# A change to a kernel

A Trainium2 kernel in raw Bass. Each change is traced through the code before it is run; then its result is given, and at the end why.

## The inputs

From the reference program:

~~~python
kernel_name = 'mk_vit_tower_d2_tok_img256_r4_b7e58d'
~~~

The reference program's inputs, by name, type and shape:

~~~text
x: float32 [8, 3, 128, 128]
L0_tok_Wp: float32 [768, 64]
L0_tok_bp: float32 [64]
L0_tok_W1: float32 [2, 64]
L0_tok_b1: float32 [64]
L0_tok_W2: float32 [64, 64]
L0_tok_b2: float32 [64]
L0_attn_gamma: float32 [64]
L0_attn_beta: float32 [64]
L0_attn_Wq: float32 [64, 256]
L0_attn_Wk: float32 [64, 256]
L0_attn_Wv: float32 [64, 256]
L0_attn_Wg: float32 [64, 256]
L0_attn_bg: float32 [256]
L0_attn_Wo: float32 [256, 64]
L0_attn_bo: float32 [64]
L0_ffn_Wr: float32 [64, 64]
L0_ffn_br: float32 [64]
L0_ffn_W1: float32 [64, 64, 128]
L0_ffn_b1: float32 [64, 128]
L0_ffn_W2: float32 [64, 128, 64]
L0_ffn_b2: float32 [64, 64]
L1_attn_W1: float32 [64, 64]
L1_attn_W2: float32 [64, 64]
L1_attn_bias: float32 [64]
L1_attn_memory_weights: float32 [41, 64]
L1_ffn_route_id: int32 [64]
L1_ffn_Wi: float32 [128, 64]
L1_ffn_bi: float32 [128]
L1_ffn_Wr: float32 [2, 16, 128, 128]
L1_ffn_br: float32 [2, 16, 128]
L1_ffn_Ws: float32 [2, 1, 128, 128]
L1_ffn_bs: float32 [2, 1, 128]
L1_ffn_Wo: float32 [64, 128]
L1_ffn_bo: float32 [64]
~~~

## The kernel

This version passes the check below. Parts that the changes do not touch are left out, as marked.

~~~python
from contextlib import ExitStack
import concourse.bass as bass
from concourse import mybir
F32 = mybir.dt.float32
F32R = mybir.dt.float32r
I32 = mybir.dt.int32
U32 = mybir.dt.uint32
ALU = mybir.AluOpType
ACT = mybir.ActivationFunctionType
AX = mybir.AxisListType
P = 128
B, CH, IMG, PATCH = 8, 3, 128, 16
NP = IMG // PATCH
T = NP * NP
N = B * T
J = N // P
TJ = T // J
D = 64
HEADS, HC = 8, 32
E, HID = 64, 128
TAPS = 40
PAIRS = TAPS // 2 + 1
NL, NE = 2, 16
EPS = 1e-5
SCALE = 1.0 / (HC ** 0.5) / (T ** 0.5)
KP = CH * PATCH
EARLY = dict(ident=(P, P), fold=(P, D), grid=(3, N), pos_w1=(3, D), pos_w2=(D + 2, D), gamma=(P, 1), beta=(P, 1),
             bg=(P, HEADS), expert_no=(P, E), off_head=(D, D), part_no=(P, 1), bo_row=(P, D))
LATE = dict(route=(P, T), wr=(D + 1, E), b1_t=(HID, E), b2e=(E, D), w2c=(P, D), mw_t=(P, PAIRS + 1), w1c=(D, D),
# ... lines 30 to 35 stand in the diff
            return ctx.enter_context(nc.sbuf_tensor(name, shape, dt))
        def sem(name):
            return ctx.enter_context(nc.semaphore(name))
        bank = [ctx.enter_context(nc.psum_tensor(f"bank{i}", [P, 512], F32)) for i in range(8)]
        early = sb("early", [P, sum(c for _, c in EARLY.values())])
        late = sb("late", [P, sum(c for _, c in LATE.values())])
        def part(tile, table, name):
            at = 0
            for n, (rows, cols) in table.items():
                if n == name:
                    return tile[0:rows, at:at + cols]
                at += cols
        ident = part(early, EARLY, "ident")
        fold = part(early, EARLY, "fold")
        grid = part(early, EARLY, "grid")
# ... lines 51 to 57 left out
        part_no = part(early, EARLY, "part_no")[0:NE]
        bo_row = part(early, EARLY, "bo_row")
        route = part(late, LATE, "route").bitcast(I32)
        wr = part(late, LATE, "wr")
        b1_t = part(late, LATE, "b1_t")
        b2e = part(late, LATE, "b2e")
        w2c = part(late, LATE, "w2c")
        mw_t = part(late, LATE, "mw_t")
        w1c = part(late, LATE, "w1c")
        bias_row = part(late, LATE, "bias_row")
        wi_t = part(late, LATE, "wi_t")
        bi = part(late, LATE, "bi")
        bs = part(late, LATE, "bs")
        ws = part(late, LATE, "ws")
        br = part(late, LATE, "br").rearrange("e (l o) -> e l o", l=NL)
        wo2_t = part(late, LATE, "wo2_t")
        bo2_row = part(late, LATE, "bo2_row")
        wide = sb("wide", [P, 8 * N])
        patches = wide[:, 0:KB * N].rearrange("p (k n) -> p k n", k=KB)
        wp = sb("wp", [P, KB, D])
# ... lines 78 to 89 stand in the diff
        mean_var = sb("mean_var", [P, J, 2])
        var_arg = sb("var_arg", [P, J])
        rstd = sb("rstd", [P, J])
        minus_half = sb("minus_half", [P, J])
        xn = sb("xn", [P, J, 2, D])
        mn_t = sb("mn_t", [P, 2, P])
        neg_bg = sb("neg_bg", [P, HEADS])
        w_qkvg = sb("w_qkvg", [P, 4, HEADS, D])
        q4 = room[:, 0 * N:2 * N].rearrange("p (l h b) -> p l h b", l=TJ, h=HEADS)
        k4 = room[:, 2 * N:4 * N].rearrange("p (l h b) -> p l h b", l=TJ, h=HEADS)
        v4 = room[:, 4 * N:6 * N].rearrange("p (l h b) -> p l h b", l=TJ, h=HEADS)
        gexp = sb("gexp", [P, HEADS, TJ, B])
        g4 = sb("g4", [P, HEADS, TJ, B])
        vt = room[0:D, 6 * N:10 * N].rearrange("p (l c) -> p l c", l=TJ)
# ... lines 104 to 107 left out
        sm_sum = sb("sm_sum", [D, 1])
        sm_rec = sb("sm_rec", [D, 1])
# ... lines 110 to 118 stand in the diff
        w1_hl = sb("w1_hl", [P, E, HID], F32R)
        w2e = sb("w2e", [HID, E, D])
        logits = sb("logits", [P, J, E])
# ... lines 122 to 124 left out
        gap = sb("gap", [P, J])
        gap_exp = sb("gap_exp", [P, J])
        gate_sum = sb("gate_sum", [P, J])
        gate = sb("gate", [P, 2, J])
# ... lines 129 to 140 stand in the diff
        w_total = sb("w_total", [D, D])
        xp = sb("xp", [P, B + N])
        total = sb("total", [D, B])
# ... lines 144 to 150 stand in the diff
        hm = wide[:, 0:4 * N].rearrange("p (u n) -> p u n", u=4)
        dma = {n: sem("dma_" + n) for n in ("early", "late", "wp", "qkvg", "wo", "w2e", "wr_t", "out")}
        dma_x = [sem(f"dma_x{k}") for k in range(KB // 2)]
        dma_w1 = [sem(f"dma_w1_{k}") for k in range(8)]
        zeroed = sem("zeroed")
        pool_step = sem("pool_step")
        dve_step = sem("dve_step")
# ... lines 158 to 165 left out
        x_norm = sem("x_norm")
        x1_turned = sem("x1_turned")
        mn_a = sem("mn_a")
# ... lines 169 to 175 stand in the diff
        vt_dve = sem("vt_dve")
        sm_bias_ready = sem("sm_bias_ready")
        sm_exp_ready = sem("sm_exp_ready")
        att_ready = sem("att_ready")
        att_turned = sem("att_turned")
# ... lines 181 to 196 stand in the diff
        comb_ready = sem("comb_ready")
        c_turned = sem("c_turned")
# ... lines 199 to 210 stand in the diff
        xp_low = sem("xp_low")
        total_ready = sem("total_ready")
# ... lines 213 to 215 left out
        t4_made = sem("t4_made")
        x4_turned = sem("x4_turned")
        x4_kept = sem("x4_kept")
        mask_ready = sem("mask_ready")
        ffn_made = sem("ffn_made")
        ffn_relu = sem("ffn_relu")
        hm_ready = sem("hm_ready")
# ... lines 223 to 230 stand in the diff
            sp.dma_start(wp[:, :, :], I["wp"]).then_inc(dma["wp"], 16)
            for k in range(KB // 2):
                sp.dma_start(patches[:, 2 * k:2 * k + 2, :], I["patches"][:, 2 * k:2 * k + 2, :]).then_inc(dma_x[k], 16)
            sp.dma_start(w_qkvg[:, :, :, :], I["qkvg"]).then_inc(dma["qkvg"], 16)
            def load_w1(k):
                if k >= 4:
                    sp.wait_ge(w1_split, k - 3)
                for r in range(2):
                    sp.dma_start(w1_raw[r * D:(r + 1) * D, (k % 4) * 8:(k % 4 + 1) * 8, :],
# ... lines 240 to 242 left out
            sp.dma_start(wo_diag[:, :, :], I["wo_diag"]).then_inc(dma["wo"], 16)
            sp.dma_start(late[:, :], I["late"]).then_inc(dma["late"], 16)
# ... lines 245 to 250 stand in the diff
            sp.wait_ge(dma["out"], 16)
        @block.gpsimd
        def _(pool):
            steps = [0]
            def kept(ins):
                steps[0] += 1
                ins.then_inc(pool_step, 1)
                pool.wait_ge(pool_step, steps[0])
            filled = [0]
            def fill(tile, value):
                filled[0] += 1
                nc.gpsimd.memset(tile, value).then_inc(zeroed, 1)
                pool.wait_ge(zeroed, filled[0])
            fill(pos_hid[D:D + 2, :], 1.0)
            fill(minus_half[:, :], -0.5)
            fill(x2_one[D:D + 1, :], 1.0)
            fill(xp[D:P, 0:B], 0.0)
            def inverse_root(n):
# ... lines 269 to 280 stand in the diff
                pool.wait_ge(dma_w1[k], 32)
                kept(nc.gpsimd.tensor_scalar(w1_hl[:, es, :], w1_raw[:, raw, :], 1.0, 0.0, ALU.mult, ALU.add))
                nc.gpsimd.tensor_tensor(w1_hl[D:P, es, :], w1_raw[D:P, raw, :], w1_hl[D:P, es, :].bitcast(F32),
# ... lines 284 to 290 stand in the diff
                                         w2c.unsqueeze(1).to_broadcast([P, PAIRS, D]), ALU.mult))
            kept(nc.gpsimd.tensor_copy(wc[0:D, 0, :], w1c))
            nc.gpsimd.tensor_tensor(w_total[:, :], mw_t[0:D, PAIRS:PAIRS + 1].to_broadcast([D, D]), w2c[0:D],
                                    ALU.mult).then_inc(wc_ready, 1)
            pool.wait_ge(wc_ready, 1)
            for k in range(8):
# ... lines 297 to 305 stand in the diff
            act.dma_start(early[:, :], I["early"]).then_inc(dma["early"], 16)
            act.wait_ge(pos_made, 1)
            A(pos_hid[0:D, :], bank[3][0:D, :], ACT.Relu).then_inc(pos_relu, 1)
            act.wait_ge(emb_made, 1)
# ... lines 310 to 355 stand in the diff
            A(half[:, :], bank[2][:, :], ACT.Copy).then_inc(conv_kept, 1)
            act.wait_ge(x4_turned, 1)
            A(x4_t[:, :], bank[5][0:D, :], ACT.Copy).then_inc(x4_kept, 1)
            act.wait_ge(ffn_made, 1)
            A(hf[:, 0, :], bank[6][:, :], ACT.Relu, bias=bi[:, 0:1]).then_inc(ffn_relu, 1)
            for l in range(NL):
                act.wait_ge(hm_used, (l + 1) * NE)
                A(hf[:, l + 1, :], bank[(7, 0)[l]][:, :], ACT.Relu, bias=bs[:, l:l + 1]).then_inc(ffn_relu, 1)
        @block.vector
        def _(dve):
            V = nc.vector
            steps = [0]
            def count(ins):
                steps[0] += 1
                ins.then_inc(dve_step, 1)
            def settle():
                dve.wait_ge(dve_step, steps[0])
# ... lines 373 to 378 stand in the diff
                settle()
                for j in range(J):
                    count(V.bn_aggr(mean_var[:, j, :], stats[:, j, :]))
                settle()
                V.tensor_scalar(var_arg[:, :], mean_var[:, :, 1], scale, shift, ALU.mult, ALU.add).then_inc(var_ready, 1)
                dve.wait_ge(rstd_ready, n + 1)
                for j in range(J):
                    for k in range(2 if n in (1, 2) else 1):
                        ins = V.tensor_scalar(dst[:, j, k, :] if n else dst[:, j // 2, j % 2, :], src[:, j, :], mean_var[:, j, 0:1], rstd[:, j:j + 1],
                                              ALU.subtract, ALU.mult)
                        if j < J - 1 or (k == 0 and n in (1, 2)):
                            count(ins)
# ... lines 391 to 418 stand in the diff
            for k in (1, 3):
                dve.wait_ge(vt_made, k + 1)
# ... lines 421 to 447 stand in the diff
            V.tensor_tensor(gap[:, :], top8[:, :, 1], top8[:, :, 0], ALU.subtract).then_inc(gap_ready, 1)
            for j in range(J):
                count(V.max_index(top_i[:, j, :], top8[:, j, :], logits[:, j, :]))
            settle()
            kept(V.tensor_copy(top_f[:, :, :], top_i[:, :, 0:2]))
            dve.wait_ge(gap_exp_ready, 1)
            kept(V.tensor_scalar(gate_sum[:, :], gap_exp[:, :], 1.0, None, ALU.add))
            kept(V.reciprocal(gate[:, 0, :], gate_sum[:, :]))
            kept(V.tensor_tensor(gate[:, 1, :], gate[:, 0, :], gap_exp[:, :], ALU.mult))
            for j in range(J):
                for k, dst in enumerate((comb1, comb2)):
                    count(V.tensor_scalar(dst[:, j, :], expert_no, top_f[:, j, k:k + 1], gate[:, k, j:j + 1], ALU.is_equal, ALU.mult))
# ... lines 460 to 495 stand in the diff
                    n = l * NE + e
                    if n >= 4:
# ... lines 498 to 505 stand in the diff
            pe.wait_ge(dma["early"], 16)
            mm(bank[3][0:D, :], pos_w1, grid, start=True, stop=True).then_inc(pos_made, 1)
            pe.wait_ge(dma["wp"], 16)
            for k in range(KB):
                if k % 2 == 0:
                    pe.wait_ge(dma_x[k // 2], 16)
                r = k % 2
                last = mm(bank[0][r * D:(r + 1) * D, :], wp[:, k, :], patches[:, k, :], start=(k < 2), stop=(k >= KB - 2))
            last.then_inc(emb_made, 1)
            pe.wait_ge(pos_relu, 1)
            pe.wait_ge(zeroed, 1)
            pe.wait_ge(emb_kept, 1)
            for j in range(J):
                dst = bank[2][:, j * D:(j + 1) * D]
                mm(dst, pos_hid[:, j * P:(j + 1) * P], pos_w2, start=True, stop=False)
                last = mm(dst, emb_half[:, j * P:(j + 1) * P], fold, start=False, stop=True)
            last.then_inc(tok_made, 1)
            pe.wait_ge(x_norm, 1)
            for q in range(2):
                last = nc.tensor.transpose(bank[4][:, q * P:(q + 1) * P], xn[:, q, :, :].rearrange("p r d -> p (r d)"), ident)
# ... lines 526 to 546 stand in the diff
                if l % 4 == 3:
                    last.then_inc(vt_made, 1)
            pe.wait_ge(att_ready, 1)
            nc.tensor.transpose(bank[0][0:D, D:2 * D], att[:, :], ident[0:D, 0:D]).then_inc(att_turned, 1)
# ... lines 551 to 619 stand in the diff
            last.then_inc(x3_turned, 1)
            pe.wait_ge(wc_ready, 1)
            pe.wait_ge(xp_top, 1)
            pe.wait_ge(xp_low, 1)
            for i in range(PAIRS):
                r, lag = i % 2, 2 * i * B
                k = P if i < PAIRS - 1 else D
                if i == 1:
                    pe.wait_ge(total_ready, 1)
                    mm(bank[2][D:P, :].rearrange("p (t b) -> p t b", b=B), w_total[:, :],
# ... lines 630 to 637 stand in the diff
            last.then_inc(x4_turned, 1)
            pe.wait_ge(x4_kept, 1)
            mm(bank[6][:, :], wi_t, x4_t[:, :], start=True, stop=True).then_inc(ffn_made, 1)
            pe.wait_ge(dma["wr_t"], 16)
            pe.wait_ge(ws_kept, 1)
            pe.wait_ge(mask_ready, 1)
            for l in range(NL):
                acc = bank[(7, 0)[l]][:, :]
                mm(acc, br[:, l, :], mask_t[:, :], start=True, stop=False)
                pe.wait_ge(ffn_relu, l + 1)
                mm(acc, ws_t[:, l, :], hf[:, l, :], start=False, stop=False)
                for e in range(NE):
                    n = l * NE + e
# ... lines 651 to 659 stand in the diff
    wide = np.zeros((P, sum(c for _, c in names.values())), np.float32)
    at = 0
    for name, (r, c) in names.items():
        wide[0:r, at:at + c] = rows[name]
        at += c
    return wide
def laid_out(x, w):
    import numpy as np
    def twice(a):
        return np.concatenate([a, a])
    def every_row(a, r=P):
        return np.broadcast_to(a.reshape(1, -1), (r, a.size))
    head = np.arange(D) // B
    t = np.arange(N) // B
    last = np.float32(NP - 1)
# ... lines 675 to 690 left out
    taps = np.zeros((PAIRS + 1, 2, D), np.float32)
    taps[0:PAIRS - 1] = mw[0:TAPS].reshape(PAIRS - 1, 2, D)
    taps[PAIRS - 1, 0] = mw[TAPS]
    taps[PAIRS, :] = mw[0]
    c["mw_t"] = taps.reshape(PAIRS + 1, P).T
    c["w1c"] = w["L1_attn_W1"]
    c["bias_row"] = every_row(w["L1_attn_bias"])
# ... lines 698 to 700 left out
    c["ws"] = w["L1_ffn_Ws"][:, 0].transpose(2, 0, 1).reshape(HID, NL * HID)
    c["br"] = w["L1_ffn_br"].transpose(1, 0, 2).reshape(NE, NL * HID)
    c["wo2_t"] = w["L1_ffn_Wo"].T
    c["bo2_row"] = every_row(w["L1_ffn_bo"])
    qkvg = np.zeros((2, D, 4, HEADS, 2, HC), np.float32)
# ... lines 706 to 719 stand in the diff
    import numpy as _np
# ... lines 721 to 734 left out
~~~

## The check

Each version is built for the chip and then run in the instruction-level simulator with its race detector on. The run must end, and the outputs must be finite and agree with the reference within bounds. A version can fail by a data race, a semaphore race, a deadlock, NaN or inf, wrong values, a read of memory that it has not written, or a refusal by the build. The simulator fills memory that was never written with NaN and refuses most reads of bytes that still belong to an earlier tile. The race detector takes semaphore waits and drains, with what follows from them, as order. Queue order serves between TensorE's matmuls and transposes, except in the row-tile case below; on another engine it does not order a compute instruction's write after an earlier compute instruction's read, whatever the distance. It also counts as data races, when nothing orders them, two engines on one PSUM bank and 32-partition quadrant, reads included; two matmuls from different row tiles of one tiling mode into one bank and quadrant; and two Pool instructions in which different Q7 cores both read or both write the same 16 partitions, the cores being counted from each operand's start partition. A wait on an engine's compute instruction covers its earlier compute instructions. Most reads of SBUF or PSUM bytes last written under another tensor's name are refused, padding included.

## Change 1, to the kernel above

~~~diff
--- before.py
+++ after.py
@@ -30,6 +30,19 @@
             bias_row=(P, D), wi_t=(D, HID), bi=(HID, 1), bs=(HID, NL), ws=(HID, NL * HID), br=(NE, NL * HID),
             wo2_t=(HID, D), bo2_row=(P, D))
 KB = CH * PATCH * PATCH // P
+PAIR_BANKS = (3, 5, 6, 7)
+GATE_STEP = 4
+FIRST_GATED = 4
+PEELED = 4
+def gate_order():
+    order, done = [], 0
+    for i in range(E // 2):
+        want = 0 if i < FIRST_GATED else 1 if i == FIRST_GATED else 2
+        pairs = list(range(done, min(done + want, i)))
+        order.append(pairs)
+        done += len(pairs)
+    return order
+GATE_ORDER = gate_order()
 def build_tower(nc, I, out):
     with ExitStack() as ctx:
         def sb(name, shape, dt=F32):
@@ -78,12 +91,9 @@
         pos_hid = sb("pos_hid", [D + 2, N])
         room = sb("room", [P, 5 * TJ * D])
         emb_half = room[:, 9 * N:10 * N]
-        h0 = sb("h0", [P, J, D])
         h0b = sb("h0b", [P, J, D])
         h1 = sb("h1", [P, J, D])
-        h2 = sb("h2", [P, J, D])
         h2b = sb("h2b", [P, J, D])
-        h3 = sb("h3", [P, J, D])
         h3b = sb("h3b", [P, J, D])
         h4 = sb("h4", [P, J, D])
         stats = sb("stats", [P, J, 6])
@@ -110,9 +120,7 @@
         att = sb("att", [D, D])
         att_t = sb("att_t", [D, D])
         o4 = gexp
-        wo_diag = sb("wo_diag", [P, HEADS, P])
-        wo_out = sb("wo_out", [P, 2, P])
-        x2_t = room[:, 8 * N:9 * N]
+        wo_diag = sb("wo_diag", [P, HEADS, J * D])
         x2_one = sb("x2_one", [D + 1, N])
         x_ab = sb("x_ab", [P, 2, N], F32R)
         w1_raw = sb("w1_raw", [P, E // 2, HID])
@@ -129,12 +137,13 @@
         comb1 = sb("comb1", [P, J, E])
         comb2 = sb("comb2", [P, J, E])
         comb = sb("comb", [P, J, 2, E])
-        c_t = room[:, 9 * N:10 * N]
+        gates_sb = room[:, 0:2 * N].rearrange("p (i n) -> p i n", i=2)
+        c_t = room[0:D, 9 * N:10 * N]
         c_high = sb("c_high", [P, N], F32R)
         c_hl = sb("c_hl", [P, N], F32R)
-        fold_r = sb("fold_r", [P, D], F32R)
+        pick = sb("pick", [P, E, D], F32R)
         hb = wide[:, 0:4 * N].rearrange("p (u n) -> p u n", u=4)
-        hg = wide[:, 4 * N:8 * N].rearrange("p (u n) -> p u n", u=4)
+        prod = wide[:, 4 * N:8 * N].rearrange("p (i n) -> p i n", i=4)
         half = sb("half", [P, N])
         mw_rel = sb("mw_rel", [P, PAIRS])
         wc = sb("wc", [P, PAIRS, D])
@@ -144,7 +153,7 @@
         route_f = sb("route_f", [P, NP, B])
         route_x = sb("route_x", [P, N])
         mask_t = sb("mask_t", [NE, N])
-        wr_t = sb("wr_t", [HID, NL * NE, HID])
+        wr_t = w1_raw
         ws_t = sb("ws_t", [HID, NL, HID])
         x4_t = room[0:D, 8 * N:9 * N]
         hf = wide[:, 4 * N:7 * N].rearrange("p (l n) -> p l n", l=NL + 1)
@@ -169,7 +178,6 @@
         mn_b = sem("mn_b")
         proj_made = sem("proj_made")
         proj_act = sem("proj_act")
-        proj_dve = sem("proj_dve")
         score_made = sem("score_made")
         vt_made = sem("vt_made")
         vt_act = sem("vt_act")
@@ -181,16 +189,12 @@
         att_t_ready = sem("att_t_ready")
         o_made = sem("o_made")
         o_gated = sem("o_gated")
-        wo_made = sem("wo_made")
-        wo_act = sem("wo_act")
-        wo_dve = sem("wo_dve")
-        t2_made = sem("t2_made")
+        h1_made = sem("h1_made")
         x2_turned = sem("x2_turned")
         x2_kept = sem("x2_kept")
         x_split = sem("x_split")
         x_high = sem("x_high")
         ws_kept = sem("ws_kept")
-        fold_ready = sem("fold_ready")
         logit_made = sem("logit_made")
         gap_ready = sem("gap_ready")
         gap_exp_ready = sem("gap_exp_ready")
@@ -199,12 +203,15 @@
         c_kept = sem("c_kept")
         c_split = sem("c_split")
         w1_split = sem("w1_split")
-        c_spread = sem("c_spread")
         h_made = sem("h_made")
         h_relu = sem("h_relu")
-        h_gated = sem("h_gated")
-        h_used = sem("h_used")
-        moe_kept = sem("moe_kept")
+        out_made = sem("out_made")
+        gate_made = sem("gate_made")
+        gate_kept = sem("gate_kept")
+        prod_ready = sem("prod_ready")
+        acc_ready = sem("acc_ready")
+        pick_ready = sem("pick_ready")
+        logits_kept = sem("logits_kept")
         t3_made = sem("t3_made")
         x3_turned = sem("x3_turned")
         xp_top = sem("xp_top")
@@ -223,8 +230,8 @@
         hm_used = sem("hm_used")
         t5_made = sem("t5_made")
         h4_ready = sem("h4_ready")
-        h_res = sem("h_res")
-        h_resb = sem("h_resb")
+        h_kept = sem("h_kept")
+        h1_kept = sem("h1_kept")
         block = ctx.enter_context(nc.Block())
         @block.sync
         def _(sp):
@@ -245,6 +252,7 @@
             sp.dma_start(w2e[:, :, :], I["w2e"]).then_inc(dma["w2e"], 16)
             for k in range(4, 8):
                 load_w1(k)
+            sp.wait_ge(w1_split, 8)
             sp.dma_start(wr_t[:, :, :], I["wr_t"]).then_inc(dma["wr_t"], 16)
             sp.wait_ge(h4_ready, 1)
             sp.dma_start(out, h4[:, :, :]).then_inc(dma["out"], 16)
@@ -269,12 +277,6 @@
                 pool.wait_ge(var_ready, n + 1)
                 nc.gpsimd.tensor_tensor(rstd[:, :], var_arg[:, :], minus_half[:, :], ALU.pow).then_inc(rstd_ready, 1)
                 pool.wait_ge(rstd_ready, n + 1)
-            def with_bias(n, res, bias, load, dst):
-                pool.wait_ge(load, 16)
-                pool.wait_ge(h_res, n + 1)
-                nc.gpsimd.tensor_tensor(dst[:, :, :], res[:, :, :], bias[:, :].unsqueeze(1).to_broadcast([P, J, D]),
-                                        ALU.add).then_inc(h_resb, 1)
-                pool.wait_ge(h_resb, max(1, n))
             def split_w1(k):
                 es = slice(k * E // 8, (k + 1) * E // 8)
                 raw = slice((k % 4) * 8, (k % 4 + 1) * 8)
@@ -284,7 +286,6 @@
                                         ALU.subtract).then_inc(w1_split, 1)
                 pool.wait_ge(w1_split, k + 1)
             inverse_root(0)
-            with_bias(0, h0, bo_row, dma["early"], h0b)
             pool.wait_ge(dma["late"], 16)
             kept(nc.gpsimd.tensor_tensor(mw_rel[:, :], mw_t[:, 0:PAIRS], mw_t[:, PAIRS:PAIRS + 1].to_broadcast([P, PAIRS]), ALU.subtract))
             kept(nc.gpsimd.tensor_tensor(wc[:, :, :], mw_rel[:, :].unsqueeze(2).to_broadcast([P, PAIRS, D]),
@@ -297,9 +298,7 @@
                 split_w1(k)
             inverse_root(1)
             inverse_root(2)
-            with_bias(2, h2, bias_row, dma["late"], h2b)
             inverse_root(3)
-            with_bias(3, h3, bo2_row, dma["late"], h3b)
         @block.scalar
         def _(act):
             A = nc.scalar.activation
@@ -310,46 +309,58 @@
             A(emb_half[:, :], bank[0][:, :], ACT.Copy).then_inc(emb_kept, 1)
             act.wait_ge(x1_turned, 1)
             A(mn_t[:, :, :].rearrange("p q n -> p (q n)"), bank[4][:, 0:2 * P], ACT.Identity, bias=beta, scale=gamma).then_inc(mn_a, 1)
-            for m, dst in enumerate((q4, k4, v4)):
-                act.wait_ge(proj_made, 2 * m + 1)
-                A(dst[:, :, 0:4, :].rearrange("p l h b -> p h l b"), bank[2 * m][:, :].rearrange("p (h l b) -> p h l b", h=4, b=B),
-                  ACT.Copy).then_inc(proj_act, 1)
             act.wait_ge(x_norm, 1)
             for h in range(HEADS):
-                act.wait_ge(proj_made, 7 + h // 4)
+                act.wait_ge(proj_made, 1 + h // 4)
                 A(gexp[:, h, :, :].rearrange("p l b -> p (l b)"), bank[6 + h // 4][:, (h % 4) * P:(h % 4 + 1) * P], ACT.Exp,
                   bias=neg_bg[:, h:h + 1], scale=-1.0).then_inc(proj_act, 1)
+            for m, dst in enumerate((q4, k4, v4)):
+                for r in range(2):
+                    act.wait_ge(proj_made, 3 + 2 * m + r)
+                    A(dst[:, :, 4 * r:4 * r + 4, :].rearrange("p l h b -> p h l b"),
+                      bank[2 * m + r][:, :].rearrange("p (h l b) -> p h l b", h=4, b=B), ACT.Copy).then_inc(proj_act, 1)
             act.wait_ge(sm_bias_ready, 1)
             A(sm_exp[:, :], sm[:, :], ACT.Exp, bias=sm_bias[:, 0:1], scale=SCALE, accum_out=sm_sum[:, 0:1]).then_inc(sm_exp_ready, 1)
             for k in (0, 2):
                 act.wait_ge(vt_made, k + 1)
                 A(vt[:, 4 * k:4 * k + 4, :].rearrange("p l c -> p (l c)"), bank[1 + k][0:D, :], ACT.Copy).then_inc(vt_act, 1)
-            act.wait_ge(wo_made, 1)
-            A(wo_out[:, 0, :], bank[0][:, 0:P], ACT.Copy).then_inc(wo_act, 1)
+            for k in range(4):
+                es = slice(k * E // 4, (k + 1) * E // 4)
+                A(pick[:, es, :], fold[:, es].unsqueeze(2).to_broadcast([P, E // 4, D]), ACT.Copy).then_inc(pick_ready, 1)
+            act.wait_ge(h1_made, 1)
+            A(h1[:, :, :].rearrange("p j d -> p (j d)"), bank[3][:, 0:J * D], ACT.Copy).then_inc(h1_kept, 1)
             act.wait_ge(x2_turned, 1)
-            A(x2_t[:, :], bank[4][:, :], ACT.Copy).then_inc(x2_kept, 1)
-            act.wait_ge(x2_kept, 1)
-            A(x2_one[0:D, :], x2_t[0:D, :], ACT.Copy).then_inc(x2_kept, 1)
-            A(x_ab[0:D, 0, :], x2_t[0:D, :], ACT.Copy).then_inc(x_high, 1)
-            act.wait_ge(gap_ready, 1)
-            A(gap_exp[:, :], gap[:, :], ACT.Exp).then_inc(gap_exp_ready, 1)
-            act.wait_ge(c_turned, 1)
-            A(c_t[:, :], bank[1][:, :], ACT.Copy).then_inc(c_kept, 1)
-            act.wait_ge(c_kept, 1)
-            A(c_hl[0:D, :], c_t[0:D, :], ACT.Copy).then_inc(c_split, 1)
+            A(x2_one[0:D, :], bank[4][0:D, :], ACT.Copy).then_inc(x2_kept, 1)
+            A(x_ab[0:D, 0, :], bank[4][0:D, :], ACT.Copy).then_inc(x_high, 1)
             act.wait_ge(dma["late"], 16)
-            def relu(e, u, first):
+            def relu(e, u, pairs_out):
                 act.wait_ge(h_made, e + 1)
+                if pairs_out is not None:
+                    act.wait_ge(out_made, pairs_out)
+                A(hb[:, u, :], bank[(0, 2)[u % 2]][:, :], ACT.Relu, bias=b1_t[:, bass.ds(e, 1)]).then_inc(h_relu, 1)
+            def keep_gates(i, u, first=False):
+                act.wait_ge(gate_made, i + 1)
                 if not first:
-                    act.wait_ge(h_gated, e - 3)
-                A(hb[:, u, :], bank[(0, 2)[u % 2]][:, :], ACT.Relu, bias=b1_t[:, bass.ds(e, 1)]).then_inc(h_relu, 1)
-            for u in range(4):
-                relu(u, u, True)
-            with act.Fori(1, E // 4) as g:
+                    act.wait_ge(prod_ready, i - 1)
+                A(gates_sb[:, u, :], bank[1][:, :], ACT.Copy).then_inc(gate_kept, 1)
+            for i, gate_pairs in enumerate(GATE_ORDER[0:2 * PEELED]):
+                for e in (2 * i, 2 * i + 1):
+                    if e == GATE_STEP:
+                        act.wait_ge(gap_ready, 1)
+                        A(gap_exp[:, :], gap[:, :], ACT.Exp).then_inc(gap_exp_ready, 1)
+                    if e == 2 * FIRST_GATED + 1:
+                        act.wait_ge(c_turned, 1)
+                        A(c_hl[0:D, :], bank[1][0:D, :], ACT.Copy).then_inc(c_split, 1)
+                        A(c_t[:, :], bank[1][0:D, :], ACT.Copy).then_inc(c_kept, 1)
+                    relu(e, e % 4, i - 1 if e >= 4 else None)
+                for p in gate_pairs:
+                    keep_gates(p, p % 2, p < 2)
+            with act.Fori(PEELED, E // 4) as g:
                 for u in range(4):
-                    relu(g * 4 + u, u, False)
-            act.wait_ge(h_used, E // 2)
-            A(half[:, :], bank[4][:, :], ACT.Copy).then_inc(moe_kept, 1)
+                    relu(g * 4 + u, u, g * 2 + (u // 2 - 1))
+                    if u % 2 == 1:
+                        keep_gates(g * 2 + (u // 2 - 1), 1 - u // 2)
+            keep_gates(E // 2 - 1, 1)
             act.wait_ge(x3_turned, 1)
             A(xp[0:D, 0:N], bank[1][0:D, :], ACT.Copy).then_inc(xp_top, 1)
             act.wait_ge(conv_made, 1)
@@ -373,6 +384,10 @@
             def kept(ins):
                 count(ins)
                 settle()
+            def res(b):
+                return bank[b][:, 0:J * D].rearrange("p (j d) -> p j d", j=J)
+            def keep(n, b, bias, dst):
+                V.tensor_tensor(dst[:, :, :], res(b), bias.unsqueeze(1).to_broadcast([P, J, D]), ALU.add).then_inc(h_kept, 1)
             def layer_norm(n, src, dst, scale, shift):
                 for j in range(J):
                     count(V.bn_stats(stats[:, j, :], src[:, j, :]))
@@ -391,28 +406,16 @@
                 ins.then_inc(x_norm, 1)
             dve.wait_ge(dma["early"], 16)
             kept(V.tensor_scalar(neg_bg[:, :], bg, -1.0, None, ALU.mult))
-            V.tensor_copy(fold_r[:, :], fold).then_inc(fold_ready, 1)
             dve.wait_ge(tok_made, 1)
-            V.tensor_copy(h0[:, :, :], bank[2][:, 0:J * D].rearrange("p (j d) -> p j d", j=J)).then_inc(h_res, 1)
-            dve.wait_ge(h_res, 1)
-            layer_norm(0, h0, xn, 1.0 + EPS, EPS * EPS)
-            dve.wait_ge(dma["late"], 16)
-            kept(V.tensor_copy(route_f[:, :, :], route.rearrange("p (b y) -> p y b", b=B)))
-            kept(V.tensor_copy(route_x[:, :].rearrange("p (y x b) -> p y x b", y=NP, b=B),
-                               route_f[:, :, :].unsqueeze(2).to_broadcast([P, NP, NP, B])))
-            V.tensor_scalar(mask_t[:, :], route_x[0:NE, :], part_no, None, ALU.is_equal).then_inc(mask_ready, 1)
-            V.tensor_tensor(ws_t[:, :, :], ws.rearrange("p (l o) -> p l o", l=NL), ident.unsqueeze(1).to_broadcast([P, NL, P]),
-                            ALU.add).then_inc(ws_kept, 1)
-            for m, dst in enumerate((q4, k4, v4)):
-                dve.wait_ge(proj_made, 2 * m + 2)
-                V.tensor_copy(dst[:, :, 4:8, :].rearrange("p l h b -> p h l b"),
-                              bank[2 * m + 1][:, :].rearrange("p (h l b) -> p h l b", h=4, b=B)).then_inc(proj_dve, 1)
+            layer_norm(0, res(2), xn, 1.0 + EPS, EPS * EPS)
+            keep(0, 2, bo_row, h0b)
+            dve.wait_ge(proj_act, HEADS)
+            kept(V.tensor_scalar(gexp[:, :, :, :], gexp[:, :, :, :], 1.0, None, ALU.add))
+            count(V.reciprocal(g4[:, :, :, :], gexp[:, :, :, :]))
             dve.wait_ge(score_made, 1)
             kept(V.tensor_tensor(sm[:, :], bank[0][0:D, 0:D], off_head, ALU.add))
             kept(V.tensor_reduce(sm_max[:, :], sm[:, :], AX.X, ALU.max))
             V.tensor_scalar(sm_bias[:, :], sm_max[:, :], -SCALE, None, ALU.mult).then_inc(sm_bias_ready, 1)
-            dve.wait_ge(proj_act, 3 + HEADS)
-            kept(V.tensor_scalar(gexp[:, :, :, :], gexp[:, :, :, :], 1.0, None, ALU.add))
             dve.wait_ge(sm_exp_ready, 1)
             kept(V.reciprocal(sm_rec[:, :], sm_sum[:, :]))
             V.tensor_scalar(att[:, :], sm_exp[:, :], sm_rec[:, 0:1], None, ALU.mult).then_inc(att_ready, 1)
@@ -421,27 +424,23 @@
                 V.tensor_copy(vt[:, 4 * k:4 * k + 4, :].rearrange("p l c -> p (l c)"), bank[1 + k][0:D, :]).then_inc(vt_dve, 1)
             dve.wait_ge(att_turned, 1)
             V.tensor_copy(att_t[:, :], bank[0][0:D, D:2 * D]).then_inc(att_t_ready, 1)
-            kept(V.reciprocal(g4[:, :, :, :], gexp[:, :, :, :]))
             for k in range(2):
                 dve.wait_ge(o_made, k + 1)
                 ls = slice(8 * k, 8 * k + 8)
                 V.tensor_tensor(o4[:, :, ls, :], bank[(7, 1)[k]][:, :].rearrange("p (l h b) -> p h l b", h=HEADS, b=B),
                                 g4[:, :, ls, :], ALU.mult).then_inc(o_gated, 1)
-            dve.wait_ge(wo_made, 2)
-            V.tensor_copy(wo_out[:, 1, :], bank[2][:, 0:P]).then_inc(wo_dve, 1)
-            dve.wait_ge(t2_made, 1)
-            dve.wait_ge(h_resb, 1)
-            V.tensor_tensor(h1[:, :, :], bank[3][:, 0:J * D].rearrange("p (j d) -> p j d", j=J), h0b[:, :, :], ALU.add).then_inc(h_res, 1)
-            dve.wait_ge(h_res, 2)
+            dve.wait_ge(h1_made, 1)
             dve.wait_ge(x1_turned, 1)
-            layer_norm(1, h1, xn, 1.0, EPS)
+            layer_norm(1, res(3), xn, 1.0, EPS)
+            dve.wait_ge(x2_turned, 1)
+            kept(V.tensor_copy(x_ab[D:P, 1, :], bank[4][D:P, :]))
+            V.tensor_tensor(x_ab[D:P, 0, :], bank[4][D:P, :], x_ab[D:P, 1, :].bitcast(F32), ALU.subtract).then_inc(x_split, 1)
             dve.wait_ge(x2_kept, 1)
-            kept(V.tensor_copy(x_ab[D:P, 1, :], x2_t[D:P, :]))
-            V.tensor_tensor(x_ab[D:P, 0, :], x2_t[D:P, :], x_ab[D:P, 1, :].bitcast(F32), ALU.subtract).then_inc(x_split, 1)
             dve.wait_ge(x_high, 1)
-            V.tensor_tensor(x_ab[0:D, 1, :], x2_t[0:D, :], x_ab[0:D, 0, :].bitcast(F32), ALU.subtract).then_inc(x_split, 1)
+            V.tensor_tensor(x_ab[0:D, 1, :], x2_one[0:D, :], x_ab[0:D, 0, :].bitcast(F32), ALU.subtract).then_inc(x_split, 1)
             dve.wait_ge(logit_made, 1)
-            kept(V.tensor_copy(logits[:, :, :], bank[7][:, 0:J * E].rearrange("p (j e) -> p j e", j=J)))
+            V.tensor_copy(logits[:, :, :], bank[7][:, 0:J * E].rearrange("p (j e) -> p j e", j=J)).then_inc(logits_kept, 1)
+            dve.wait_ge(logits_kept, 1)
             for j in range(J):
                 count(V.max(top8[:, j, :], logits[:, j, :]))
             settle()
@@ -460,36 +459,45 @@
             settle()
             for k in range(2):
                 V.tensor_tensor(comb[:, :, k, :], comb1[:, :, :], comb2[:, :, :], ALU.add).then_inc(comb_ready, 1)
-            dve.wait_ge(c_kept, 1)
-            kept(V.tensor_copy(c_high[D:P, :], c_t[D:P, :]))
-            V.tensor_tensor(c_hl[D:P, :], c_t[D:P, :], c_high[D:P, :].bitcast(F32), ALU.subtract).then_inc(x_split, 1)
-            def gated(e, u, first):
-                dve.wait_ge(h_relu, e + 1)
-                dve.wait_ge(c_spread, e + 1)
+            dve.wait_ge(c_turned, 1)
+            kept(V.tensor_copy(c_high[D:P, :], bank[1][D:P, :]))
+            V.tensor_tensor(c_hl[D:P, :], bank[1][D:P, :], c_high[D:P, :].bitcast(F32), ALU.subtract).then_inc(x_split, 1)
+            dve.wait_ge(dma["late"], 16)
+            kept(V.tensor_copy(route_f[:, :, :], route.rearrange("p (b y) -> p y b", b=B)))
+            kept(V.tensor_copy(route_x[:, :].rearrange("p (y x b) -> p y x b", y=NP, b=B),
+                               route_f[:, :, :].unsqueeze(2).to_broadcast([P, NP, NP, B])))
+            V.tensor_scalar(mask_t[:, :], route_x[0:NE, :], part_no, None, ALU.is_equal).then_inc(mask_ready, 1)
+            V.tensor_tensor(ws_t[:, :, :], ws.rearrange("p (l o) -> p l o", l=NL), ident.unsqueeze(1).to_broadcast([P, NL, P]),
+                            ALU.add).then_inc(ws_kept, 1)
+            def gated(i, u):
+                dve.wait_ge(out_made, i + 1)
+                dve.wait_ge(gate_kept, i + 1)
+                V.tensor_tensor(prod[:, u, :], bank[PAIR_BANKS[u]][:, :], gates_sb[:, u % 2, :], ALU.mult).then_inc(prod_ready, 1)
+            def summed(i, u, first):
+                dve.wait_ge(prod_ready, i + 1)
                 if not first:
-                    dve.wait_ge(h_used, h_pair[u // 2])
-                V.tensor_tensor(hg[:, u, :], bank[(3, 5, 6, 7)[u]][:, :], hb[:, u, :], ALU.mult).then_inc(h_gated, 1)
-            for u in range(4):
-                gated(u, u, True)
-            with dve.Fori(1, E // 4) as g:
-                h_pair = (g * 2 - 1, g * 2)
+                    dve.wait_ge(acc_ready, i - 1)
+                V.tensor_tensor(half[:, :], prod[:, 0, :] if first else half[:, :], prod[:, u, :], ALU.add).then_inc(acc_ready, 1)
+            gated(0, 0)
+            gated(1, 1)
+            gated(2, 2)
+            summed(1, 1, True)
+            gated(3, 3)
+            summed(2, 2, False)
+            with dve.Fori(1, E // 8) as g:
                 for u in range(4):
-                    gated(g * 4 + u, u, False)
-            def residual(made, src_bank, before, dst, bias_count):
-                dve.wait_ge(made, 1)
-                if bias_count:
-                    dve.wait_ge(h_resb, bias_count)
-                V.tensor_tensor(dst[:, :, :], bank[src_bank][:, 0:J * D].rearrange("p (j d) -> p j d", j=J), before[:, :, :], ALU.add).then_inc(h_res, 1)
-            residual(t3_made, 0, h1, h2, 0)
-            dve.wait_ge(h_res, 3)
-            layer_norm(2, h2, xn, 1.0, EPS)
+                    gated(g * 4 + u, u)
+                    summed(g * 4 + (u - 1), (u - 1) % 4, False)
+            dve.wait_ge(t3_made, 1)
+            layer_norm(2, res(4), xn, 1.0, EPS)
+            keep(2, 4, bias_row, h2b)
             dve.wait_ge(x3_turned, 1)
             V.tensor_copy(xp[D:P, B:B + N], bank[1][D:P, :]).then_inc(xp_low, 1)
             dve.wait_ge(xp_top, 1)
             V.tensor_reduce(total[:, :], xp[0:D, 0:N].rearrange("p (t b) -> p b t", b=B), AX.X, ALU.add).then_inc(total_ready, 1)
-            residual(t4_made, 3, h2b, h3, 2)
-            dve.wait_ge(h_res, 4)
-            layer_norm(3, h3, xn, 1.0, EPS)
+            dve.wait_ge(t4_made, 1)
+            layer_norm(3, res(3), xn, 1.0, EPS)
+            keep(3, 3, bo2_row, h3b)
             for l in range(NL):
                 dve.wait_ge(ffn_relu, l + 1)
                 for e in range(NE):
@@ -498,8 +506,7 @@
                         dve.wait_ge(hm_used, n - 3)
                     V.scalar_tensor_tensor(hm[:, n % 4, :], route_x[:, :], float(e), hf[:, l, :], ALU.is_equal, ALU.mult).then_inc(hm_ready, 1)
             dve.wait_ge(t5_made, 1)
-            dve.wait_ge(h_resb, 3)
-            V.tensor_tensor(h4[:, :, :], bank[1][:, 0:J * D].rearrange("p (j d) -> p j d", j=J), h3b[:, :, :], ALU.add).then_inc(h4_ready, 1)
+            V.tensor_copy(h4[:, :, :], res(1)).then_inc(h4_ready, 1)
         @block.tensor
         def _(pe):
             mm = nc.tensor.matmul
@@ -526,21 +533,21 @@
             last.then_inc(x1_turned, 1)
             pe.wait_ge(dma["qkvg"], 16)
             pe.wait_ge(mn_a, 1)
-            for m in range(4):
+            for n, m in enumerate((3, 0, 1, 2)):
+                if n == 2:
+                    pe.wait_ge(h_kept, 1)
                 for h in range(HEADS):
                     for q in range(2):
                         last = mm(bank[2 * m + h // 4][q * D:(q + 1) * D, (h % 4) * P:(h % 4 + 1) * P],
                                   w_qkvg[:, m, h, :], mn_t[:, q, :], start=True, stop=True)
                     if h % 4 == 3:
                         last.then_inc(proj_made, 1)
-            pe.wait_ge(proj_act, 2)
-            pe.wait_ge(proj_dve, 2)
+            pe.wait_ge(proj_act, HEADS + 4)
             for l in range(TJ):
                 last = mm(bank[0][0:D, 0:D], q4[:, l, :, :].rearrange("p h b -> p (h b)"),
                           k4[:, l, :, :].rearrange("p h b -> p (h b)"), start=(l == 0), stop=(l == TJ - 1))
             last.then_inc(score_made, 1)
-            pe.wait_ge(proj_act, 3)
-            pe.wait_ge(proj_dve, 3)
+            pe.wait_ge(proj_act, HEADS + 6)
             for l in range(TJ):
                 last = nc.tensor.transpose(bank[1 + l // 4][0:D, (l % 4) * P:(l % 4 + 1) * P],
                                            v4[:, l, :, :].rearrange("p h b -> p (h b)"), ident)
@@ -551,69 +558,87 @@
             pe.wait_ge(att_t_ready, 1)
             pe.wait_ge(vt_act, 2)
             pe.wait_ge(vt_dve, 2)
-            pe.wait_ge(proj_act, 3 + HEADS)
             for l in range(TJ):
                 last = mm(bank[(7, 1)[l // 8]][:, (l % 8) * D:(l % 8 + 1) * D], vt[:, l, :], att_t[:, :], start=True, stop=True)
                 if l % 8 == 7:
                     last.then_inc(o_made, 1)
+            def open_with(dst, kept_h):
+                mm(bank[dst][:, 0:J * D], ident, kept_h[:, :, :].rearrange("p j d -> p (j d)"), start=True, stop=False)
+            open_with(3, h0b)
             pe.wait_ge(dma["wo"], 16)
             pe.wait_ge(o_gated, 2)
-            for q in range(2):
-                rows = slice(q * D, (q + 1) * D)
-                for h in range(HEADS):
-                    last = mm(bank[(0, 2)[q]][:, 0:P], wo_diag[rows, h, :], o4[rows, h, :, :].rearrange("p l b -> p (l b)"),
-                              start=(h == 0), stop=(h == HEADS - 1))
-                last.then_inc(wo_made, 1)
-            pe.wait_ge(wo_act, 1)
-            nc.tensor.transpose(bank[3][:, 0:P], wo_out[:, 0, :], ident)
-            pe.wait_ge(wo_dve, 1)
-            nc.tensor.transpose(bank[3][:, P:2 * P], wo_out[:, 1, :], ident).then_inc(t2_made, 1)
+            for h in range(HEADS):
+                last = mm(bank[3][:, 0:J * D], o4[:, h, :, :].rearrange("p l b -> p (l b)"), wo_diag[:, h, :],
+                          start=False, stop=(h == HEADS - 1))
+            last.then_inc(h1_made, 1)
             pe.wait_ge(x_norm, 2)
             for j in range(J):
                 last = nc.tensor.transpose(bank[4][:, j * P:(j + 1) * P], xn[:, j, :, :].rearrange("p k d -> p (k d)"), ident)
             last.then_inc(x2_turned, 1)
             pe.wait_ge(dma["late"], 16)
-            pe.wait_ge(x2_kept, 2)
+            pe.wait_ge(x2_kept, 1)
             for j in range(J):
                 last = mm(bank[7][:, j * E:(j + 1) * E], x2_one[:, j * P:(j + 1) * P], wr, start=True, stop=True)
             last.then_inc(logit_made, 1)
-            pe.wait_ge(comb_ready, 2)
-            for j in range(J):
-                last = nc.tensor.transpose(bank[1][:, j * P:(j + 1) * P], comb[:, j, :, :].rearrange("p k e -> p (k e)"), ident)
-            last.then_inc(c_turned, 1)
-            pe.wait_ge(c_kept, 1)
-            mm(bank[4][0:D, :], b2e, c_t[0:D, :], start=True, stop=False)
-            pe.wait_ge(c_split, 1)
-            pe.wait_ge(x_split, 3)
-            pe.wait_ge(fold_ready, 1)
-            pe.wait_ge(dma["w2e"], 16)
+            pe.wait_ge(h1_kept, 1)
+            pe.wait_ge(x_high, 1)
+            pe.wait_ge(x_split, 2)
+            def first_layer(e):
+                if e % 8 == 0:
+                    pe.wait_ge(w1_split, e // 8 + 1)
+                if e >= 2:
+                    pe.wait_ge(h_relu, e - 1)
+                mm(bank[(0, 2)[e % 2]][:, :], w1_hl[:, e, :], x_ab[:, 0, :], start=True, stop=False)
+                mm(bank[(0, 2)[e % 2]][:, :], w1_hl[:, e, :], x_ab[:, 1, :], start=False, stop=True).then_inc(h_made, 1)
             def second_layer(i):
-                pe.wait_ge(h_gated, 2 * i + 2)
+                pe.wait_ge(h_relu, 2 * i + 2)
+                if i >= 4:
+                    pe.wait_ge(prod_ready, i - 3)
                 for k in range(2):
                     e = 2 * i + k
-                    last = mm(bank[4][k * D:(k + 1) * D, :], w2e[:, e, :], hg[:, e % 4, :], start=(e == 1), stop=(e >= E - 2))
-                last.then_inc(h_used, 1)
-            for i in range(E // 2):
-                for e in (2 * i, 2 * i + 1):
-                    if e % 8 == 0:
-                        pe.wait_ge(w1_split, e // 8 + 1)
-                    if e >= 4:
-                        pe.wait_ge(h_gated, e - 3)
-                    mm(bank[(3, 5, 6, 7)[e % 4]][:, :], fold_r[:, e:e + 1].to_broadcast([P, P]), c_hl[:, :],
-                       start=True, stop=True).then_inc(c_spread, 1)
-                    if e >= 2:
-                        pe.wait_ge(h_relu, e - 1)
-                    mm(bank[(0, 2)[e % 2]][:, :], w1_hl[:, e, :], x_ab[:, 0, :], start=True, stop=False)
-                    mm(bank[(0, 2)[e % 2]][:, :], w1_hl[:, e, :], x_ab[:, 1, :], start=False, stop=True).then_inc(h_made, 1)
+                    last = mm(bank[PAIR_BANKS[i % 4]][k * D:(k + 1) * D, :], w2e[:, e, :], hb[:, e % 4, :], start=True, stop=True)
+                last.then_inc(out_made, 1)
+            def gates(i):
+                if i >= 1:
+                    pe.wait_ge(gate_kept, i)
+                mm(bank[1][:, :], pick[:, 2 * i:2 * i + 2, :].rearrange("p e d -> p (e d)"), c_hl[:, :],
+                   start=True, stop=True).then_inc(gate_made, 1)
+            pe.wait_ge(dma["w2e"], 16)
+            for i, gate_pairs in enumerate(GATE_ORDER):
+                first_layer(2 * i)
+                if i == FIRST_GATED:
+                    pe.wait_ge(comb_ready, 2)
+                    for j in range(J):
+                        last = nc.tensor.transpose(bank[1][:, j * P:(j + 1) * P], comb[:, j, :, :].rearrange("p k e -> p (k e)"), ident)
+                    last.then_inc(c_turned, 1)
+                first_layer(2 * i + 1)
+                if i == FIRST_GATED:
+                    pe.wait_ge(c_split, 1)
+                    pe.wait_ge(x_split, 3)
+                    pe.wait_ge(c_kept, 1)
+                    pe.wait_ge(pick_ready, 4)
+                for p in gate_pairs[0:1]:
+                    gates(p)
+                if i == 4:
+                    pe.wait_ge(logits_kept, 1)
                 if i >= 1:
                     second_layer(i - 1)
+                for p in gate_pairs[1:]:
+                    gates(p)
+            open_with(4, h1)
+            for j in range(J):
+                mm(bank[4][:, j * D:(j + 1) * D], c_t[:, j * P:(j + 1) * P], b2e, start=False, stop=False)
             second_layer(E // 2 - 1)
-            def fold_rows(dst, made):
+            gates(E // 2 - 1)
+            def fold_rows(dst, src, last_part, made=None):
                 for j in range(J):
-                    last = mm(bank[dst][:, j * D:(j + 1) * D], half[:, j * P:(j + 1) * P], fold, start=True, stop=True)
-                last.then_inc(made, 1)
-            pe.wait_ge(moe_kept, 1)
-            fold_rows(0, t3_made)
+                    last = mm(bank[dst][:, j * D:(j + 1) * D], src[:, j * P:(j + 1) * P], fold, start=False, stop=last_part)
+                if last_part:
+                    last.then_inc(made, 1)
+            pe.wait_ge(acc_ready, E // 2 - 2)
+            fold_rows(4, half, False)
+            pe.wait_ge(prod_ready, E // 2)
+            fold_rows(4, prod[:, 3, :], True, t3_made)
             pe.wait_ge(x_norm, 3)
             for j in range(J):
                 last = nc.tensor.transpose(bank[1][:, j * P:(j + 1) * P], xn[:, j, :, :].rearrange("p k d -> p (k d)"), ident)
@@ -630,8 +655,10 @@
                        total[:, :].unsqueeze(1).to_broadcast([D, T, B]), start=True, stop=False)
                 last = mm(bank[2][r * D:(r + 1) * D, lag:N], wc[0:k, i, :], xp[0:k, 0:N - lag], start=(i == 0), stop=(i >= PAIRS - 2))
             last.then_inc(conv_made, 1)
+            pe.wait_ge(h_kept, 2)
+            open_with(3, h2b)
             pe.wait_ge(conv_kept, 1)
-            fold_rows(3, t4_made)
+            fold_rows(3, half, True, t4_made)
             pe.wait_ge(x_norm, 4)
             for j in range(J):
                 last = nc.tensor.transpose(bank[5][0:D, j * P:(j + 1) * P], xn[:, j, 0, :], ident)
@@ -651,9 +678,11 @@
                     pe.wait_ge(hm_ready, n + 1)
                     last = mm(acc, wr_t[:, n, :], hm[:, n % 4, :], start=False, stop=(e == NE - 1))
                     last.then_inc(hm_used, 1)
+            pe.wait_ge(h_kept, 3)
+            open_with(1, h3b)
             pe.wait_ge(ffn_relu, NL + 1)
             for j in range(J):
-                last = mm(bank[1][:, j * D:(j + 1) * D], hf[:, NL, j * P:(j + 1) * P], wo2_t, start=True, stop=True)
+                last = mm(bank[1][:, j * D:(j + 1) * D], hf[:, NL, j * P:(j + 1) * P], wo2_t, start=False, stop=True)
             last.then_inc(t5_made, 1)
 def table(names, rows):
     import numpy as np
@@ -706,14 +735,14 @@
     for m, n in enumerate("qkvg"):
         for r in range(2):
             qkvg[r, :, m, :, r, :] = w["L0_attn_W" + n].reshape(D, HEADS, HC)
-    wo = np.zeros((2, 2, HC, HEADS, 2, D), np.float32)
-    for r in range(2):
-        wo[:, r, :, :, r, :] = w["L0_attn_Wo"].reshape(HEADS, HC, D).transpose(1, 0, 2)
+    wo = np.zeros((J, HC, HEADS, J, D), np.float32)
+    for j in range(J):
+        wo[j, :, :, j, :] = w["L0_attn_Wo"].reshape(HEADS, HC, D).transpose(1, 0, 2)
     patches = x.reshape(B, CH, NP, PATCH, NP, PATCH).transpose(1, 3, 5, 2, 4, 0).reshape(KB, P, N)
     return dict(
         early=table(EARLY, c), late=table(LATE, c),
         patches=patches.transpose(1, 0, 2), wp=w["L0_tok_Wp"].reshape(KB, P, D).transpose(1, 0, 2),
-        qkvg=qkvg.reshape(P, 4, HEADS, D), wo_diag=wo.reshape(P, HEADS, P),
+        qkvg=qkvg.reshape(P, 4, HEADS, D), wo_diag=wo.reshape(P, HEADS, J * D),
         w1=w["L0_ffn_W1"].transpose(1, 0, 2), w2e=w["L0_ffn_W2"].transpose(1, 0, 2),
         wr_t=w["L1_ffn_Wr"].transpose(3, 0, 1, 2).reshape(HID, NL * NE, HID))
 def kernel(**inputs):
~~~

### Trace

1. Hunks, in order.
- Constants `PAIR_BANKS`, `GATE_ORDER`.
- `h0`, `h2`, `h3` dropped; `wo_diag` widens to J*D; `wo_out` and `x2_t` dropped.
- New `gates_sb` (room 0:2N), `pick` (F32R, [P,E,D]) and `prod` (wide 4N:8N); `c_t` takes 64 rows; `wr_t = w1_raw`.
- Semaphores swapped; SP waits `w1_split` 8 before the `wr_t` load.
- Pool loses `with_bias`.
- Scalar: gates first, all six q/k/v copies, `pick`, `h1`, direct reads of banks 4 and 1, `keep_gates`.
- Vector: `layer_norm` reads PSUM, `keep`, `gated`/`summed`.
- Tensor: projection order (3,0,1,2), `open_with`, new expert loop, accumulating `fold_rows`.
- Host: new `wo` layout.

2. Sizes. T=64, N=512, J=4, TJ=16, J*D=256. `GATE_ORDER`: i=0..3 empty, i=4 [0], i=5 [1,2], i=6 [3,4], i=7 [5,6], i≥8 [i-1]. Pairs 0..30 are covered and `gates(31)` follows the loop. The scalar `Fori` at g=4 keeps gates 7 and 8, at g=15 gates 29 and 30, then 31. The slot is p%2 in both forms. The two engines agree.

3. Space. Removed: `wr_t` 16 KiB, three h tiles 3 KiB, `wo_out` 1 KiB, `fold_r` 256 B. Added: `pick` 16 KiB, `wo_diag` +4 KiB. The net is slightly negative. `w1_raw` is [128,32,128], the shape of the old `wr_t`. Its reload waits `w1_split` 8, the last Pool read, and the tensor name is unchanged.

4. Projections. m=3 writes banks 6 and 7 (`proj_made` 1, 2), q banks 0 and 1 (3, 4), k banks 2 and 3, v banks 4 and 5. Scalar waits `3 + 2*m + r`, which matches.
- Bank 2 is read by `layer_norm(0, res(2))` and `keep(0, 2, ...)`. The k writes wait `h_kept` 1, which covers the earlier vector reads.
- Bank 4 is read under `mn_a`, which TensorE waits for.
- Scores wait `proj_act` 12 (8 gates, then q and k). The v transposes wait 14, which also frees banks 6 and 7. Closed.

5. Vector `gexp`/`g4`. `count(V.reciprocal(g4, gexp))` is settled by the next `kept`. That comes before `o4 = gexp` is overwritten and before `g4` is read. Safe.

6. Bank 3, `open_with(3, h0b)`. It follows `vt_act` 2, which covers the scalar read of bank 3 (k=2). `h0b` is covered by `h_kept` 1. `start=True` then sets the bits on columns 0:256 and the eight head matmuls accumulate. Shapes: lhsT [128,128], rhs [128,256]. The host's block diagonal over j matches partitions (j, HC).

7. Who reads bank 3 after `h1_made`? Two engines wait on the same value.
- Scalar: `act.wait_ge(h1_made, 1)`, then `A(h1..., bank[3][:, 0:J * D], ACT.Copy).then_inc(h1_kept, 1)`.
- Vector: `dve.wait_ge(h1_made, 1)`, `dve.wait_ge(x1_turned, 1)`, then `layer_norm(1, res(3), xn, 1.0, EPS)`. Its first instructions are `V.bn_stats(stats[:, j, :], src[:, j, :])` on `bank[3][:, 0:256]`, all 128 partitions.

Question: does anything order the scalar copy against those reads?
- Is the scalar copy before the vector reads? The only wait on `h1_kept` is `pe.wait_ge(h1_kept, 1)`, after `logit_made`. Before `bn_stats` the vector engine has seen scalar progress only through `sm_exp_ready` and, via TensorE's `o_made`, `vt_act` 2. Both precede the `h1` copy in the scalar queue.
- Are the vector reads before the scalar copy? The scalar engine waits only on `h1_made` there. That descends from `o_gated` 2, which precedes the norm.
- The unprinted lines 391 onward stand in the diff, and the printed body of `layer_norm` waits only on `dve_step` and `rstd_ready`. `rstd_ready` 2 comes from Pool after `var_ready`, with no scalar link.

So the two readers are unordered on bank 3 in all four quadrants. The Trainium skill, page "PSUM — Partial Sum Buffer", states that any two engines on one bank and quadrant collide, a ScalarE read against a VectorE read included, whether or not the columns overlap. The check counts this as a data race. In the old code only the vector engine read bank 3 at this point. The fault holds on every schedule.

8. Is anything earlier broken?
- Bank 2 at `tok_made` is read by the vector engine alone until `h_kept` 1.
- Bank 0: the q copy ends before the scores (`proj_act` 12). The vector engine reads the scores and `att_t` alone.
- `pick` reads `fold`. The early DMA is covered through `pos_made`, since TensorE waits `dma["early"]` first. The four writes hit disjoint slices. The ScalarE write to an F32R tile has the form of the existing `x_ab` and `c_hl` copies. A step-0 input is new on this engine, and the Trainium skill does not say that it is refused.
- `bn_stats` and `tensor_scalar` take one PSUM tensor input each, and `keep` takes one PSUM and one SBUF input. All legal.

9. Bank 4 after `x2_turned`. Scalar reads partitions 0:64 and vector reads 64:128. These are different quadrants, which the rule allows. Bank 1 after `c_turned` has the same split, and `gates(0)` waits `c_split`, `x_split` 3 and `c_kept`. Both close.

10. Expert loop.
- `second_layer(0)` writes bank 3 after `h1_kept` and after `x_norm` 2.
- `second_layer(3)` runs at i=4 into bank 7, behind `logits_kept`.
- `second_layer(4)` at i=5 waits `prod_ready` 1, which needs `gate_kept` 1. Gate 0 was issued at i=4 and kept after relu(9). No cycle.
- At i=5, `gates(1)` waits `gate_kept` 1. `gates(2)` waits `gate_kept` 2, kept after relu(11), which needs `out_made` 4, already issued. `keep_gates(2)` waits `prod_ready` 1. It advances.
- The scalar wait on `gap_ready` at e=4 depends on `logit_made` only. `comb_ready` follows before i=4.
- `prod` slot reuse: `gated(4, 0)` overwrites slot 0, read by `summed(1)`. `summed(2)` waited `acc_ready` 1 beforehand. `gated(5, 1)` is covered as well. `gated(6, 2)` follows `summed(4)`, which waited `acc_ready` 3, covering `summed(3)`. Closed.
- `summed` runs for i=1..30, giving 30 = `E // 2 - 2`. Slot 3 holds pair 31 for the last fold.

11. Tail. `open_with(4, h1)` follows `x_high` and `x_split`. The folds address columns whose bits are set. `open_with(3, h2b)` waits `h_kept` 2 and `open_with(1, h3b)` waits `h_kept` 3. Bank 4 and the later bank 3 are read by the vector engine alone. `hf` overlays `prod` only after `t3_made`. No further bank conflict appears there.

12. Weighing. No build refusal or deadlock follows from the printed lines, and space shrinks. The one fault found is step 7: the scalar `h1` copy and the vector `bn_stats` of `layer_norm(1, res(3), ...)` both read bank 3, released by `h1_made` 1 with no order between them. The forecast is a PSUM bank conflict reported as a data race.

Verdict before the run: it fails with a data race (chance of passing: 7 in 100).

### Result

The version failed with a data race.

~~~text
PsumBankConflict: PSUM bank conflict (core 0): DVE READ(bank3) and the earlier Activation READ(bank3) both use PSUM bank 3, partitions 0-31, and nothing orders them: the earlier instruction is Activation instruction #26 and engine DVE is only synchronized with Activation instructions through #21.
Prior Instruction I-205 : ACT Activation wait:S[h1_made]>=1 out=[dt.float32@h1_set:[[256, 128], [1, 256]]] in=[dt.float32@bank3_set:[[512, 128], [1, 256]], 0, 1, 0] func=ActivationFunctionType.Copy  update:S[h1_kept]++1
Current Instruction I-409 : DVE BNStats wait:S[x1_turned]>=1 out=[dt.float32@stats_set:[[24, 128], [1, 6]]] in=[dt.float32@bank3_set:[[512, 128], [1, 64]]]  update:S[dve_step]++1
~~~

## Why change 1 failed

Another version passed the same check. Against the failing version (the hunks that bear on the fault; 13 others are left out):

~~~diff
--- before.py
+++ after.py
@@ -327,7 +332,7 @@
             for k in range(4):
                 es = slice(k * E // 4, (k + 1) * E // 4)
                 A(pick[:, es, :], fold[:, es].unsqueeze(2).to_broadcast([P, E // 4, D]), ACT.Copy).then_inc(pick_ready, 1)
-            act.wait_ge(h1_made, 1)
+            act.wait_ge(x_norm, 2)
             A(h1[:, :, :].rearrange("p j d -> p (j d)"), bank[3][:, 0:J * D], ACT.Copy).then_inc(h1_kept, 1)
             act.wait_ge(x2_turned, 1)
             A(x2_one[0:D, :], bank[4][0:D, :], ACT.Copy).then_inc(x2_kept, 1)
~~~

The change leaves the residual sum in bank 3 and gives it two readers, both released by `h1_made` 1. ScalarE runs `act.wait_ge(h1_made, 1)` and copies `bank[3][:, 0:J * D]` into `h1` (I-205, Activation instruction #26). VectorE runs `dve.wait_ge(h1_made, 1)`, `dve.wait_ge(x1_turned, 1)` and then `layer_norm(1, res(3), xn, 1.0, EPS)`, whose first `bn_stats` reads 64 columns of the same bank (I-409). VectorE never waits on `h1_kept`. The message says it is synchronized with Activation only through #21, so #26 is unordered. In the earlier passing kernel bank 3 had a single reader at this point, the VectorE add into `h1`, and the norm read SBUF.

The deciding rule comes from the Trainium skill, page "PSUM — Partial Sum Buffer": two engines on one bank and 32-partition quadrant collide, read against read included. The message agrees with it.

The repair replaces the scalar wait with `act.wait_ge(x_norm, 2)`. `x_norm` 2 is raised by the last `tensor_scalar` of that norm, which covers its earlier reads of bank 3 and still follows `h1_made`. The copy therefore starts after VectorE has left the bank, which is a real cure.

A chip could be harmed where the two reads overlap in time: that page reports `PSUM_COLLISION`, status 1004, and mostly wrong data for colliding readers (not run here).

The trace in hindsight. Step 7 decided it, naming the pair that the message reports. Its claim that the vector engine had seen scalar progress "only" through `sm_exp_ready` and `vt_act` 2 passes over `dve.wait_ge(proj_act, HEADS)`. Those gate activations come earlier in the scalar queue, so the conclusion stands. Step 10's slot reuse holds: the wait of `summed(4)` on `acc_ready` 3 covers `summed(3)` and with it `summed(2)`, the reader of slot 2, which the step leaves unnamed. Step 8's open doubt, the step-0 `fold` input of the `pick` copies, is settled for the build and simulator only: the passing version keeps those lines. Step 8 leaned partly on the form of existing copies; the net of step 3 follows from printed lines.

To carry over. To carry over: when a change keeps a result in PSUM and lets both ScalarE and VectorE read it in one bank and quadrant, check that something orders one reader after the other's completion; a shared wait on the matmul's semaphore leaves two reads of one bank and quadrant unordered.
